# Adaptive layer-norm transformer layer with grouped attention and routed mixture-of-experts

A Trainium2 kernel in raw Bass, and a series of changes to it. Each change is traced through the code, then its result is given.

The five engines each run their own instruction stream over four batch rows, and named semaphores order them. In each row the vector, scalar and gpsimd engines normalise and rotate while the tensor engine projects; attention then runs 64 steps of `logits` and `attend`, with `divide(u)` closing each of eight (half, head-group) units and `project_out` and `add_out` forming the residual. The feed-forward part routes tokens on the vector engine and streams 34 weight chunks through the two slots of `w1_ring` and `w2_ring`. The sync engine loads a routed chunk when `chunk_used` shows its slot free, and the tensor engine reads it once `chunk_loaded` reaches the full count. Most vector and gpsimd instructions that depend on earlier ones of the same engine wait through a `Chain` semaphore.

## The inputs

The reference program's inputs, by name, type and shape:

~~~text
L0_attn_x: float32 [4, 1024, 256]
L0_attn_Wq: float32 [256, 256]
L0_attn_Wk: float32 [256, 64]
L0_attn_Wv: float32 [256, 64]
L0_attn_Wout: float32 [256, 256]
L0_ffn_gate_w: float32 [64, 256]
L0_ffn_gate_bias: float32 [64]
L0_ffn_w1: float32 [64, 64, 256]
L0_ffn_w2: float32 [64, 256, 64]
L0_ffn_shared_up: float32 [256, 256]
L0_ffn_shared_down: float32 [256, 256]
L0_c: float32 [4, 256]
L0_wmod: float32 [256, 1536]
~~~

## The kernel

This version passes the check below.

~~~python
from contextlib import ExitStack
import numpy as np
import concourse.bass as bass
from concourse import mybir
F32 = mybir.dt.float32
BF16 = mybir.dt.bfloat16
ALU = mybir.AluOpType
ACT = mybir.ActivationFunctionType
AX = mybir.AxisListType
P = 128
B, T, C = 4, 1024, 256
NT = T // P
CK = C // P
NH, NKV, HD = 16, 4, 16
G = NH // NKV
NQK = NH + NKV
QKV = (NH + 2 * NKV) * HD
HALF = HD // 2
PARTS = 6
KS = PARTS * HD
E, NG, TOPG, TOPK = 64, 8, 4, 6
EG = E // NG
EI = 64
SH = 256
RSF = 2.5
TH = 512
NTH = T // TH
TPH = TH // P
HB = 4
NHB = NT // HB
NSH = SH // P
NCH = E * EI // P
NQ = NSH + NCH
MODS = (0, 1, 3, 4)
STEPS = NTH * NKV * NT
MASKED, SENTINEL, CHOSEN = -3.0e38, -3.2e38, 3.0e38
LN_EPS, RMS_EPS, SUM_EPS = 1e-5, 1e-6, 1e-20
def hold(eng, held, sem, value):
    eng.wait_ge(sem, value)
    eng.sem_inc(held, 1)
class Chain:
    def __init__(self, eng, sem, held, base=0, row=None, per=0):
        self.eng, self.sem, self.held, self.base, self.row, self.per = eng, sem, held, base, row, per
        self.n = 0
    def add(self, ins):
        ins.then_inc(self.sem, 1)
        self.n += 1
    def settle(self, apart=False):
        k = self.base + self.n
        if self.row is not None:
            k = self.row * self.per + k
        if apart:
            hold(self.eng, self.held, self.sem, k)
        else:
            self.eng.wait_ge(self.sem, k)
    def step(self, ins, apart=False):
        self.add(ins)
        self.settle(apart)
DVE_ROW = 156
POOL_ROW = 12
def adaln_layer(nc, x, cT, wmod, wq, wk, wv, wout, gate_w, gate_bias, w1, w2, up, down, cos, sin,
                eye, before, out):
    wT = nc.dram_tensor("gate_weights_T", [E, T], F32, kind="Internal").ap()
    with ExitStack() as ctx:
        def sb(name, shape, dt=F32):
            return ctx.enter_context(nc.sbuf_tensor(name, shape, dt))
        def sem(name):
            return ctx.enter_context(nc.semaphore(name))
        psum = ctx.enter_context(nc.psum_tensor("psum", [P, 8, 512], F32))
        ident = sb("ident", [P, P])
        ident_b = sb("ident_b", [P, P], BF16)
        cos_sb, sin_sb = sb("cos_sb", [P, NT, HALF]), sb("sin_sb", [P, NT, HALF])
        before_sb = sb("before_sb", [P, NG, NG])
        bias_sb = sb("bias_sb", [P, E])
        wqkv_sb = sb("wqkv_sb", [P, CK, QKV])
        wout_sb = sb("wout_sb", [P, NKV, C])
        gate_sb = sb("gate_sb", [P, CK, E])
        minus_half = sb("minus_half", [P, 2 * NT])
        c_sb = sb("c_sb", [P, CK, B])
        silu = sb("silu", [P, CK, B])
        modcol = sb("modcol", [P, len(MODS) * CK, B])
        modrow = sb("modrow", [P, 2, B, C])
        xs = sb("xs", [P, B * NT, C])
        stats = sb("stats", [P, NT, 6])
        mv = sb("mv", [P, NT, 2])
        rstd = sb("rstd", [P, NT])
        curmod = sb("curmod", [P, len(MODS) * CK])
        xn = sb("xn", [P, NT, C])
        hT = sb("hT", [P, CK, T])
        qkv = sb("qkv", [P, HB, QKV])
        squares = sb("squares", [P, NH * HD])
        ssq = sb("ssq", [P, NT, 2])
        rrms = sb("rrms", [P, NT, 2])
        rope = [sb(f"rope{i}", [P, HB, NQK, HALF]) for i in range(4)]
        rot = sb("rot", [P, HB, NQK, HD])
        rest = sb("rest", [P, HB, NQK, HD])
        stack = sb("stack", [P, HB, NQK, PARTS, HD], BF16)
        QT = sb("QT", [KS, NH, T], BF16)
        KT = sb("KT", [KS, NKV, T], BF16)
        V1 = sb("V1", [P, NT, NKV, 2 * HD])
        probs = sb("probs", [P, 3, G, TH])
        o_sb = sb("o_sb", [P, 2, TH])
        o_den = sb("o_den", [P, TH])
        encT = sb("encT", [P, NKV, T])
        gated_y = sb("gated_y", [P, 2, C])
        w1_ring = sb("w1_ring", [P, 2, CK, P])
        w2_ring = sb("w2_ring", [P, 2, C])
        flat = probs[:, :, :, :].rearrange("p a g t -> p (a g t)")
        wmod_sb = flat[:, 0:CK * 6 * C].rearrange("p (k n) -> p k n", k=CK)
        siluB = flat[:, CK * 6 * C:CK * 6 * C + CK * B * P].rearrange("p (k b n) -> p k b n", k=CK, b=B)
        gw_ring = flat[:, 0:2 * T].rearrange("p (s t) -> p s t", s=2)
        hid = flat[:, 2 * T:4 * T].rearrange("p (s g t) -> p s g t", s=2, g=NTH)
        relu_w = flat[:, 4 * T:5 * T].rearrange("p (g t) -> p g t", g=NTH)
        wT_sb = encT[0:E, 0, :]
        rowtmp = encT[:, 0:2, :].rearrange("p a t -> p (a t)")
        rflat = rot[:, :, :, :].rearrange("p a h d -> p (a h d)")
        scores = rflat[:, 0:NT * E]
        sbias = rflat[:, NT * E:2 * NT * E]
        VW = E + 2
        restf = rest[:, :, :, :].rearrange("p a h d -> p (a h d)")
        cand = restf[:, 0:NT * VW].rearrange("p (t v) -> p t v", t=NT)
        wdense = restf[:, NT * VW:NT * (VW + E)].rearrange("p (t e) -> p t e", t=NT)
        tmp = [r[:, :, :, :].rearrange("p a h d -> p (a h d)") for r in rope]
        x_loaded = sem("x_loaded")
        w_loaded = sem("w_loaded")
        wmod_loaded = sem("wmod_loaded")
        zeros_set = sem("zeros_set")
        dve_chain = sem("dve_chain")
        pool_chain = sem("pool_chain")
        held = sem("held")
        held_pool = sem("held_pool")
        held_sp = sem("held_sp")
        held_pe = sem("held_pe")
        consts_set = sem("consts_set")
        silu_exp = sem("silu_exp")
        silu_ready = sem("silu_ready")
        mod_cols = sem("mod_cols")
        mod_rows = sem("mod_rows")
        mod_done = sem("mod_done")
        stats_ready = sem("stats_ready")
        rstd_ready = sem("rstd_ready")
        xn_ready = sem("xn_ready")
        xnT_ready = sem("xnT_ready")
        hT_ready = sem("hT_ready")
        qkv_psum = sem("qkv_psum")
        qkv_copied = sem("qkv_copied")
        squares_ready = sem("squares_ready")
        rrms_ready = sem("rrms_ready")
        rot_done = sem("rot_done")
        parts_ready = sem("parts_ready")
        q_stacked = sem("q_stacked")
        k_stacked = sem("k_stacked")
        v_ready = sem("v_ready")
        stackT_psum = sem("stackT_psum")
        stackT_dve = sem("stackT_dve")
        stackT_act = sem("stackT_act")
        logits_ready = sem("logits_ready")
        exp_done = sem("exp_done")
        pv_done = sem("pv_done")
        o_copied = sem("o_copied")
        enc_ready = sem("enc_ready")
        y_psum = sem("y_psum")
        y_read = sem("y_read")
        logit_psum = sem("logit_psum")
        escore = sem("escore")
        w_ready = sem("w_ready")
        wT_psum = sem("wT_psum")
        wT_copied = sem("wT_copied")
        wT_stored = sem("wT_stored")
        chunk_loaded = [sem(f"chunk_loaded{s}") for s in range(2)]
        gw_loaded = [sem(f"gw_loaded{s}") for s in range(2)]
        h_psum = sem("h_psum")
        weighted = sem("weighted")
        hid_ready = sem("hid_ready")
        chunk_used = sem("chunk_used")
        row_done = sem("row_done")
        stored = sem("stored")
        block = ctx.enter_context(nc.Block())
        @block.sync
        def _(sp):
            sp.dma_start(c_sb[:, :, :], cT.rearrange("(k p) b -> p k b", p=P)).then_inc(wmod_loaded, 16)
            sp.dma_start(wmod_sb, wmod.rearrange("(k p) n -> p k n", p=P)).then_inc(wmod_loaded, 16)
            sp.dma_start(ident[:, :], eye).then_inc(w_loaded, 16)
            sp.dma_start(cos_sb[:, :, :], cos.rearrange("(t p) f -> p t f", p=P)).then_inc(w_loaded, 16)
            sp.dma_start(sin_sb[:, :, :], sin.rearrange("(t p) f -> p t f", p=P)).then_inc(w_loaded, 16)
            sp.dma_start(before_sb[:, :, :], before.unsqueeze(0).broadcast_to([P, NG, NG])).then_inc(w_loaded, 16)
            sp.dma_start(bias_sb[:, :], gate_bias.unsqueeze(0).broadcast_to([P, E])).then_inc(w_loaded, 16)
            sp.dma_start(wqkv_sb[:, :, 0:C], wq.rearrange("(k p) n -> p k n", p=P)).then_inc(w_loaded, 16)
            sp.dma_start(wqkv_sb[:, :, C:C + 64], wk.rearrange("(k p) n -> p k n", p=P)).then_inc(w_loaded, 16)
            sp.dma_start(wqkv_sb[:, :, C + 64:QKV], wv.rearrange("(k p) n -> p k n", p=P)).then_inc(w_loaded, 16)
            sp.dma_start(gate_sb[:, :, :], gate_w.rearrange("(k p) e -> p k e", p=P)).then_inc(w_loaded, 16)
            sp.wait_ge(zeros_set, 1)
            wo = wout.rearrange("(k g h) c -> g h k c", k=NKV, g=G)
            for g in range(G):
                sp.dma_start(wout_sb[32 * g:32 * g + HD, :, :], wo[g]).then_inc(w_loaded, 16)
            with sp.Fori(0, B) as b:
                sp.dma_start(xs[:, bass.ds(b * NT, NT), :],
                             x[bass.ds(b * T, T), :].rearrange("(t p) c -> p t c", p=P)).then_inc(x_loaded, 16)
                hold(sp, held_sp, x_loaded, b * 16 + 16)
                for q in range(NSH):
                    sp.dma_start(w1_ring[:, q, :, :],
                                 up[:, q * P:(q + 1) * P].rearrange("(k p) n -> p k n", p=P)
                                 ).then_inc(chunk_loaded[q], 16)
                    sp.dma_start(w2_ring[:, q, :], down[q * P:(q + 1) * P, :]).then_inc(chunk_loaded[q], 16)
                hold(sp, held_sp, wT_copied, b + 1)
                sp.dma_start(wT, wT_sb).then_inc(wT_stored, 16)
                hold(sp, held_sp, wT_stored, b * 16 + 16)
                with sp.Fori(0, NCH // 2) as i:
                    for j in range(2):
                        hold(sp, held_sp, chunk_used, b * NQ + i * 2 + (j + 1))
                        sp.dma_start(w1_ring[:, j, :, :],
                                     w1[:, bass.ds(i * 2 * P + j * P, P)].rearrange("(k p) n -> p k n", p=P)
                                     ).then_inc(chunk_loaded[j], 16)
                        sp.dma_start(w2_ring[:, j, :], w2[bass.ds(i * 2 * P + j * P, P), :]
                                     ).then_inc(chunk_loaded[j], 16)
                        for k in range(2):
                            src = wT[bass.ds(i * 4 + (2 * j + k), 1), :].broadcast_to([EI, T])
                            sp.dma_start(gw_ring[EI * k:EI * k + EI, j, :], src).then_inc(gw_loaded[j], 16)
                for h in range(2):
                    hold(sp, held_sp, row_done, b * 2 + (h + 1))
                    n = NT // 2
                    sp.dma_start(out[bass.ds(b * T + h * (T // 2), T // 2), :].rearrange("(t p) c -> p t c", p=P),
                                 xs[:, bass.ds(b * NT + h * n, n), :]).then_inc(stored, 16)
                hold(sp, held_sp, stored, b * 32 + 32)
        @block.tensor
        def _(pe):
            def psum_b(k):
                return psum[:, k, :].bitcast(BF16)
            pe.wait_ge(wmod_loaded, 32)
            pe.wait_ge(silu_ready, 1)
            for m, mod in enumerate(MODS):
                for k in range(CK):
                    o = psum[:, 0, (m * CK + k) * B:(m * CK + k + 1) * B]
                    for c in range(CK):
                        mm = pe.matmul(o, wmod_sb[:, c, mod * C + k * P:mod * C + (k + 1) * P], silu[:, c, :],
                                       start=(c == 0), stop=(c == CK - 1))
            mm.then_inc(mod_cols, 1)
            for r, mod in enumerate((2, 5)):
                for b in range(B):
                    o = psum[:, 1 + r * 2 + b // 2, (b % 2) * C:(b % 2 + 1) * C]
                    for c in range(CK):
                        mm = pe.matmul(o, siluB[:, c, b, :], wmod_sb[:, c, mod * C:(mod + 1) * C],
                                       start=(c == 0), stop=(c == CK - 1))
            mm.then_inc(mod_rows, 1)
            pe.wait_ge(w_loaded, 16 * 13)
            pe.wait_ge(consts_set, 1)
            pe.wait_ge(mod_done, 1)
            with pe.Fori(0, B) as b:
                def norm_transposes(which, i):
                    n = which * NT + i
                    pe.wait_ge(xn_ready, b * 2 * NT + (n + 1))
                    if i >= 2:
                        pe.wait_ge(hT_ready, b * 2 * NT + (n - 1))
                    for k in range(CK):
                        mm = pe.transpose(psum[:, i % 2, k * P:(k + 1) * P], xn[:, i, k * P:(k + 1) * P], ident[:, :])
                    mm.then_inc(xnT_ready, 1)
                def project(i):
                    pe.wait_ge(hT_ready, b * 2 * NT + (i + 1))
                    if i >= 2:
                        pe.wait_ge(qkv_copied, b * NT + (i - 1))
                    for k in range(CK):
                        mm = pe.matmul(psum[:, 2 + i % 2, 0:QKV], hT[:, k, i * P:(i + 1) * P], wqkv_sb[:, k, :],
                                       start=(k == 0), stop=(k == CK - 1))
                    mm.then_inc(qkv_psum, 1)
                def stack_transposes(hb):
                    for ii in range(HB):
                        i = hb * HB + ii
                        for part in range(3):
                            if ii == 0 and part == 0:
                                pe.wait_ge(q_stacked, b * NHB + (hb + 1))
                                pe.wait_ge(parts_ready, b * NHB + (hb + 1))
                            if ii == 0 and part == 2:
                                pe.wait_ge(k_stacked, b * NHB + (hb + 1))
                            if i >= 1:
                                if part == 1:
                                    pe.wait_ge(stackT_act, b * NT + i)
                                elif part == 0:
                                    pe.wait_ge(stackT_dve, b * 2 * NT + (2 * i - 1))
                                else:
                                    pe.wait_ge(stackT_dve, b * 2 * NT + 2 * i)
                            n = 8 if part < 2 else NKV
                            for h in range(n):
                                mm = pe.transpose(psum_b(4 + part)[0:KS, h * P:(h + 1) * P],
                                                  stack[:, ii, part * 8 + h, :, :].rearrange("p a d -> p (a d)"),
                                                  ident_b[:, :])
                            mm.then_inc(stackT_psum, 1)
                for hb in range(NHB):
                    for i in range(hb * HB, (hb + 1) * HB):
                        norm_transposes(0, i)
                        project(i)
                    stack_transposes(hb)
                def logits(st, pair):
                    th, kv, s = st // (NKV * NT), st // NT % NKV, st % NT
                    n = 2 * st + pair
                    if n >= 3:
                        pe.wait_ge(exp_done, b * 2 * STEPS + (n - 2))
                    for k in range(2):
                        mm = pe.matmul(psum[:, 2 * (n % 3) + k, :], KT[:, kv, s * P:(s + 1) * P],
                                       QT[:, kv * G + 2 * pair + k, th * TH:(th + 1) * TH], start=True, stop=True)
                    mm.then_inc(logits_ready, 1)
                def attend(st):
                    kv, s = st // NT % NKV, st % NT
                    pe.wait_ge(exp_done, b * 2 * STEPS + (2 * st + 2))
                    if s == 0 and st >= NT:
                        pe.wait_ge(o_copied, b * NTH * NKV + st // NT)
                    for g in range(G):
                        mm = pe.matmul(psum[32 * g:32 * g + 32, 6, :], V1[:, s, kv, :], probs[:, st % 3, g, :],
                                       start=(s == 0), stop=(s == NT - 1))
                    mm.then_inc(pv_done, 1)
                def project_out(i):
                    pe.wait_ge(enc_ready, b * NTH * NKV + (i // TPH + 1) * NKV)
                    if i >= 1:
                        pe.wait_ge(y_read, b * NT + i)
                    for kv in range(NKV):
                        mm = pe.matmul(psum[:, 7, (i % 2) * C:(i % 2 + 1) * C], encT[:, kv, i * P:(i + 1) * P],
                                       wout_sb[:, kv, :], start=(kv == 0), stop=(kv == NKV - 1))
                    mm.then_inc(y_psum, 1)
                pe.wait_ge(stackT_act, b * NT + NT)
                pe.wait_ge(stackT_dve, b * 2 * NT + 2 * NT)
                pe.wait_ge(v_ready, b * NHB + NHB)
                for st in range(STEPS + 1):
                    if st < STEPS:
                        logits(st, 0)
                        logits(st, 1)
                    if st >= 1:
                        attend(st - 1)
                    r = st - NKV * NT - 3
                    if r >= 0 and r < TPH:
                        project_out(r)
                for i in range(TPH, NT):
                    project_out(i)
                for i in range(NT):
                    norm_transposes(1, i)
                for i in range(NT):
                    pe.wait_ge(hT_ready, b * 2 * NT + (NT + i + 1))
                    for k in range(CK):
                        mm = pe.matmul(psum[:, 2, i * E:(i + 1) * E], hT[:, k, i * P:(i + 1) * P], gate_sb[:, k, :],
                                       start=(k == 0), stop=(k == CK - 1))
                mm.then_inc(logit_psum, 1)
                def up_chunk(slot, first, row_q, chunks_before):
                    for g in range(NTH):
                        if not first:
                            pe.wait_ge(hid_ready, row_q * 2 + (g - 1))
                        if g == 0:
                            pe.wait_ge(chunk_loaded[slot], chunks_before * 32 + 32)
                        for k in range(CK):
                            mm = pe.matmul(psum[:, g, :], w1_ring[:, slot, k, :], hT[:, k, g * TH:(g + 1) * TH],
                                           start=(k == 0), stop=(k == CK - 1))
                        mm.then_inc(h_psum, 1)
                def down_chunk(slot, first, row_q):
                    for i in range(NT):
                        if i % TPH == 0:
                            pe.wait_ge(hid_ready, row_q * 2 + (i // TPH + 1))
                        mm = pe.matmul(psum[:, 4 + i // 2, (i % 2) * C:(i % 2 + 1) * C],
                                       hid[:, slot, i // TPH, (i % TPH) * P:(i % TPH + 1) * P], w2_ring[:, slot, :],
                                       start=(first and i % 2 == 0), stop=True, skip_group_check=True)
                    mm.then_inc(chunk_used, 1)
                PER_SLOT = NQ // 2
                up_chunk(0, True, b * NQ, b * PER_SLOT)
                up_chunk(1, False, b * NQ + 1, b * PER_SLOT)
                down_chunk(0, True, b * NQ)
                hold(pe, held_pe, w_ready, b + 1)
                for i in range(NT):
                    mm = pe.transpose(psum[0:E, 2 + i // TPH, (i % TPH) * P:(i % TPH + 1) * P],
                                      wdense[:, i, :], ident[:, :])
                mm.then_inc(wT_psum, 1)
                with pe.Fori(0, NCH // 2) as i:
                    for j in range(2):
                        up_chunk(j, False, b * NQ + i * 2 + (NSH + j), b * PER_SLOT + i + 1)
                        down_chunk(1 - j, False, b * NQ + i * 2 + (NSH + j - 1))
                down_chunk(1, False, b * NQ + (NQ - 1))
        @block.scalar
        def _(act):
            act.wait_ge(wmod_loaded, 32)
            act.activation(silu[:, :, :], c_sb[:, :, :], ACT.Exp, scale=-1.0).then_inc(silu_exp, 1)
            with act.Fori(0, B) as b:
                def modulate(which, i):
                    n = which * NT + i
                    act.wait_ge(xnT_ready, b * 2 * NT + (n + 1))
                    if i == 0:
                        act.wait_ge(stats_ready, b * 2 + (which + 1))
                    for k in range(CK):
                        m = 2 * which * CK + k
                        a = act.activation(hT[:, k, i * P:(i + 1) * P], psum[:, i % 2, k * P:(k + 1) * P], ACT.Identity,
                                           bias=curmod[:, m:m + 1], scale=curmod[:, m + CK:m + CK + 1])
                    a.then_inc(hT_ready, 1)
                for hb in range(NHB):
                    for ii in range(HB):
                        modulate(0, hb * HB + ii)
                    for ii in range(HB):
                        i = hb * HB + ii
                        act.wait_ge(qkv_copied, b * NT + (i + 1))
                        act.activation(squares[:, 0:NH * HD], qkv[:, ii, 0:NH * HD], ACT.Square,
                                       accum_out=ssq[:, i, 0:1]).then_inc(squares_ready, 1)
                        act.wait_ge(squares_ready, b * 2 * NT + (2 * i + 1))
                        act.activation(squares[:, 0:NKV * HD], qkv[:, ii, NH * HD:NQK * HD], ACT.Square,
                                       accum_out=ssq[:, i, 1:2]).then_inc(squares_ready, 1)
                        act.wait_ge(squares_ready, b * 2 * NT + (2 * i + 2))
                    act.wait_ge(parts_ready, b * NHB + (hb + 1))
                    for src, dst in ((0, 1), (0, 3), (5, 2)):
                        a = act.activation(stack[:, :, 0:NH, dst, :], stack[:, :, 0:NH, src, :], ACT.Copy)
                    a.then_inc(q_stacked, 1)
                    for ii in range(HB):
                        i = hb * HB + ii
                        act.wait_ge(stackT_psum, b * 3 * NT + (3 * i + 2))
                        act.activation(QT[:, 8:16, i * P:(i + 1) * P],
                                       psum[:, 5, :].bitcast(BF16)[0:KS, :].rearrange("p (h t) -> p h t", h=8),
                                       ACT.Copy).then_inc(stackT_act, 1)
                for st in range(STEPS):
                    for pair in range(2):
                        n = 2 * st + pair
                        act.wait_ge(logits_ready, b * 2 * STEPS + (n + 1))
                        if st >= 3 and pair == 0:
                            act.wait_ge(pv_done, b * STEPS + (st - 2))
                        act.activation(probs[:, st % 3, 2 * pair:2 * pair + 2, :], psum[:, 2 * (n % 3):2 * (n % 3) + 2, :],
                                       ACT.Exp).then_inc(exp_done, 1)
                for i in range(NT):
                    modulate(1, i)
                act.wait_ge(logit_psum, b + 1)
                act.activation(scores, psum[:, 2, :], ACT.Exp, scale=-1.0).then_inc(escore, 1)
        @block.gpsimd
        def _(pool):
            pool.memset(wout_sb[:, :, :], 0.0).then_inc(zeros_set, 1)
            pool.memset(V1[:, :, :, HD:2 * HD], 1.0)
            pool.memset(minus_half[:, :], -0.5).then_inc(consts_set, 1)
            pool.wait_ge(consts_set, 1)
            with pool.Fori(0, B) as b:
                ch = Chain(pool, pool_chain, held_pool, 0, b, POOL_ROW)
                def rstd_of(which):
                    hold(pool, held_pool, stats_ready, b * 2 + (which + 1))
                    ch.step(pool.tensor_scalar(rstd[:, :], mv[:, :, 1], LN_EPS, None, ALU.add))
                    pool.tensor_tensor(rstd[:, :], rstd[:, :], minus_half[:, 0:NT], ALU.pow).then_inc(rstd_ready, 1)
                rstd_of(0)
                for hb in range(NHB):
                    t = slice(hb * HB, (hb + 1) * HB)
                    hold(pool, held_pool, squares_ready, b * 2 * NT + (hb + 1) * 2 * HB)
                    ch.add(pool.tensor_scalar(rrms[:, t, 0], ssq[:, t, 0], 1.0 / (NH * HD), RMS_EPS, ALU.mult, ALU.add))
                    ch.step(pool.tensor_scalar(rrms[:, t, 1], ssq[:, t, 1], 1.0 / (NKV * HD), RMS_EPS, ALU.mult, ALU.add))
                    ch.step(pool.tensor_tensor(rrms[:, t, :], rrms[:, t, :],
                                               minus_half[:, 0:2 * HB].rearrange("p (t k) -> p t k", k=2), ALU.pow),
                            apart=True)
                    pool.tensor_scalar(rrms[:, t, 0], rrms[:, t, 0], HD ** -0.5, None, ALU.mult).then_inc(rrms_ready, 1)
                    pool.tensor_copy(V1[:, t, :, 0:HD],
                                     qkv[:, :, NQK * HD:QKV].rearrange("p t (k d) -> p t k d", k=NKV)).then_inc(v_ready, 1)
                    hold(pool, held_pool, parts_ready, b * NHB + (hb + 1))
                    for src, dst in ((0, 2), (0, 4)):
                        ch.add(pool.tensor_copy(stack[:, :, NH:NQK, dst, :], stack[:, :, NH:NQK, src, :]))
                    ch.settle(apart=True)
                    pool.tensor_copy(stack[:, :, NH:NQK, 1, :], stack[:, :, NH:NQK, 5, :]).then_inc(k_stacked, 1)
                rstd_of(1)
                assert ch.n == POOL_ROW
        @block.vector
        def _(dve):
            su = Chain(dve, dve_chain, held)
            dve.wait_ge(silu_exp, 1)
            su.step(dve.tensor_scalar(silu[:, :, :], silu[:, :, :], 1.0, None, ALU.add))
            su.step(dve.reciprocal(silu[:, :, :], silu[:, :, :]))
            su.step(dve.tensor_tensor(silu[:, :, :], silu[:, :, :], c_sb[:, :, :], ALU.mult))
            su.add(dve.tensor_copy(siluB.rearrange("p k b n -> p (k b) n"),
                                   silu[:, :, :].rearrange("p k b -> p (k b)").unsqueeze(2).broadcast_to([P, CK * B, P])))
            dve.wait_ge(w_loaded, 16 * 13)
            su.add(dve.tensor_copy(ident_b[:, :], ident[:, :]))
            su.settle()
            dve.sem_inc(silu_ready, 1)
            dve.wait_ge(mod_cols, 1)
            su.step(dve.tensor_copy(modcol[:, :, :].rearrange("p m b -> p (m b)"), psum[:, 0, 0:len(MODS) * CK * B]))
            for m in (1, 3):
                v = modcol[:, m * CK:(m + 1) * CK, :]
                su.add(dve.tensor_scalar(v, v, 1.0, None, ALU.add))
            dve.wait_ge(mod_rows, 1)
            for r in range(2):
                row = modrow[:, r, :, :].rearrange("p b c -> p (b c)")
                half = rowtmp[:, r * B * C:(r + 1) * B * C]
                for a, n in ((0, half.shape[1] // 2), (1, half.shape[1] // 2)):
                    hs, rs = half[:, a * n:(a + 1) * n], row[:, a * n:(a + 1) * n]
                    g = psum[:, 1 + 2 * r + a, :]
                    su.step(dve.tensor_scalar(hs, g, 0.0, 2.0, ALU.is_ge, ALU.mult))
                    su.step(dve.tensor_scalar(hs, hs, -1.0, None, ALU.add))
                    su.step(dve.tensor_tensor(rs, hs, g, ALU.mult))
                    su.step(dve.scalar_tensor_tensor(out=rs, in0=rs, scalar=0.25, in1=hs, op0=ALU.max, op1=ALU.mult))
            dve_setup = su.n
            dve.sem_inc(mod_done, 1)
            with dve.Fori(0, B) as b:
                ch = Chain(dve, dve_chain, held, dve_setup, b, DVE_ROW)
                def xrow(i):
                    return xs[:, bass.ds(b * NT + i, 1), :].squeeze(1)
                def normalise(which):
                    for i in range(NT):
                        ch.add(dve.bn_stats(stats[:, i, :], xrow(i)))
                    ch.settle(apart=True)
                    if which == 0:
                        ch.add(dve.tensor_copy(curmod[:, :], modcol[:, :, bass.ds(b, 1)].squeeze(2)))
                    for i in range(NT):
                        ch.add(dve.bn_aggr(mv[:, i, :], stats[:, i, :]))
                    ch.settle()
                    dve.sem_inc(stats_ready, 1)
                    dve.wait_ge(rstd_ready, b * 2 + (which + 1))
                    for i in range(NT):
                        dve.tensor_scalar(xn[:, i, :], xrow(i), mv[:, i, 0:1], rstd[:, i:i + 1],
                                          ALU.subtract, ALU.mult).then_inc(xn_ready, 1)
                hold(dve, held, x_loaded, b * 16 + 16)
                normalise(0)
                for hb in range(NHB):
                    for ii in range(HB):
                        i = hb * HB + ii
                        dve.wait_ge(qkv_psum, b * NT + (i + 1))
                        if hb and ii == 0:
                            dve.wait_ge(v_ready, b * NHB + hb)
                        dve.tensor_copy(qkv[:, ii, :], psum[:, 2 + i % 2, 0:QKV]).then_inc(qkv_copied, 1)
                    dve.wait_ge(rrms_ready, b * NHB + (hb + 1))
                    for ii in range(HB):
                        i = hb * HB + ii
                        q, k = qkv[:, ii, 0:NH * HD], qkv[:, ii, NH * HD:NQK * HD]
                        ch.add(dve.tensor_scalar(q, q, rrms[:, i, 0:1], None, ALU.mult))
                        ch.add(dve.tensor_scalar(k, k, rrms[:, i, 1:2], None, ALU.mult))
                    ch.settle()
                    v = qkv[:, :, 0:NQK * HD].rearrange("p t (h d) -> p t h d", h=NQK)
                    cs = cos_sb[:, hb * HB:(hb + 1) * HB, :].unsqueeze(2).broadcast_to([P, HB, NQK, HALF])
                    sn = sin_sb[:, hb * HB:(hb + 1) * HB, :].unsqueeze(2).broadcast_to([P, HB, NQK, HALF])
                    for n, (part, tab) in enumerate(((0, cs), (1, sn), (1, cs), (0, sn))):
                        ch.add(dve.tensor_tensor(rope[n][:, :, :, :], v[:, :, :, part * HALF:(part + 1) * HALF], tab,
                                                 ALU.mult))
                    ch.settle()
                    ch.add(dve.tensor_tensor(rot[:, :, :, 0:HALF], rope[0][:, :, :, :], rope[1][:, :, :, :], ALU.subtract))
                    ch.step(dve.tensor_tensor(rot[:, :, :, HALF:HD], rope[2][:, :, :, :], rope[3][:, :, :, :], ALU.add))
                    if hb:
                        dve.wait_ge(stackT_psum, b * 3 * NT + hb * HB * 3)
                    part = [stack[:, :, :, k, :] for k in range(PARTS)]
                    r3, s3 = rot[:, :, :, :], rest[:, :, :, :]
                    ch.step(dve.tensor_copy(part[0], r3))
                    ch.step(dve.tensor_tensor(s3, r3, part[0], ALU.subtract))
                    ch.step(dve.tensor_copy(part[5], s3))
                    ch.add(dve.tensor_tensor(stack[:, :, 0:NH, 4, :], rest[:, :, 0:NH, :], stack[:, :, 0:NH, 5, :],
                                             ALU.subtract))
                    ch.step(dve.tensor_tensor(stack[:, :, NH:NQK, 3, :], rest[:, :, NH:NQK, :],
                                              stack[:, :, NH:NQK, 5, :], ALU.subtract))
                    dve.sem_inc(parts_ready, 1)
                    for ii in range(HB):
                        i = hb * HB + ii
                        dve.wait_ge(stackT_psum, b * 3 * NT + (3 * i + 1))
                        dve.tensor_copy(QT[:, 0:8, i * P:(i + 1) * P],
                                        psum[:, 4, :].bitcast(BF16)[0:KS, :].rearrange("p (h t) -> p h t", h=8)
                                        ).then_inc(stackT_dve, 1)
                        dve.wait_ge(stackT_psum, b * 3 * NT + (3 * i + 3))
                        dve.tensor_copy(KT[:, :, i * P:(i + 1) * P],
                                        psum[:, 6, :].bitcast(BF16)[0:KS, 0:NKV * P].rearrange("p (h t) -> p h t", h=NKV)
                                        ).then_inc(stackT_dve, 1)
                def divide(u):
                    th, kv = u // NKV, u % NKV
                    dve.wait_ge(pv_done, b * STEPS + (u + 1) * NT)
                    dve.tensor_copy(o_sb[:, u % 2, :], psum[:, 6, :]).then_inc(o_copied, 1)
                    hold(dve, held, o_copied, b * NTH * NKV + (u + 1))
                    ch.step(dve.stream_shuffle(o_den[:, :], o_sb[:, u % 2, :], [HD] * 32))
                    ch.step(dve.reciprocal(o_den[:, :], o_den[:, :]))
                    dve.tensor_tensor(encT[:, kv, th * TH:(th + 1) * TH], o_sb[:, u % 2, :], o_den[:, :],
                                      ALU.mult).then_inc(enc_ready, 1)
                def add_out(i):
                    dve.wait_ge(y_psum, b * NT + (i + 1))
                    dve.tensor_tensor(gated_y[:, i % 2, :], psum[:, 7, (i % 2) * C:(i % 2 + 1) * C],
                                      modrow[:, 0, bass.ds(b, 1), :].squeeze(1), ALU.mult).then_inc(y_read, 1)
                    dve.wait_ge(y_read, b * NT + (i + 1))
                    ch.add(dve.tensor_tensor(xrow(i), xrow(i), gated_y[:, i % 2, :], ALU.add))
                for u in range(NTH * NKV):
                    if u == NKV:
                        for i in range(TPH):
                            add_out(i)
                    divide(u)
                for i in range(TPH, NT):
                    add_out(i)
                ch.settle(apart=True)
                normalise(1)
                dve.wait_ge(escore, b + 1)
                ch.step(dve.tensor_scalar(scores, scores, 1.0, None, ALU.add))
                ch.step(dve.reciprocal(scores, scores))
                sc3 = scores.rearrange("p (t e) -> p t e", t=NT)
                sb3 = sbias.rearrange("p (t e) -> p t e", t=NT)
                ch.step(dve.tensor_tensor(sb3, sc3, bias_sb[:, :].unsqueeze(1).broadcast_to([P, NT, E]), ALU.add))
                sg = sbias.rearrange("p (g e) -> p g e", e=EG)
                hi = tmp[0][:, 0:NT * NG * 4].rearrange("p (g e) -> p g e", e=4)
                lo = tmp[1][:, 0:NT * NG * 4].rearrange("p (g e) -> p g e", e=4)
                ch.add(dve.tensor_tensor(hi, sg[:, :, 0:4], sg[:, :, 4:8], ALU.max))
                ch.step(dve.tensor_tensor(lo, sg[:, :, 0:4], sg[:, :, 4:8], ALU.min))
                for w, off in ((2, 0), (1, 256)):
                    mn = tmp[2][:, off:off + NT * NG * w].rearrange("p (g e) -> p g e", e=w)
                    mx = tmp[2][:, 128 + off:128 + off + NT * NG * w].rearrange("p (g e) -> p g e", e=w)
                    hi2 = tmp[3][:, off:off + NT * NG * w].rearrange("p (g e) -> p g e", e=w)
                    lo2 = tmp[3][:, 128 + off:128 + off + NT * NG * w].rearrange("p (g e) -> p g e", e=w)
                    ch.add(dve.tensor_tensor(hi2, hi[:, :, 0:w], hi[:, :, w:2 * w], ALU.max))
                    ch.add(dve.tensor_tensor(mn, hi[:, :, 0:w], hi[:, :, w:2 * w], ALU.min))
                    ch.step(dve.tensor_tensor(mx, lo[:, :, 0:w], lo[:, :, w:2 * w], ALU.max))
                    ch.step(dve.tensor_tensor(lo2, mn, mx, ALU.max))
                    hi, lo = hi2, lo2
                gs = tmp[2][:, 512:576]
                ch.step(dve.tensor_tensor(gs, hi.squeeze(2), lo.squeeze(2), ALU.add))
                gs2 = gs.rearrange("p (t g) -> p t g", t=NT)
                vi = gs2.unsqueeze(3).broadcast_to([P, NT, NG, NG])
                vj = gs2.unsqueeze(2).broadcast_to([P, NT, NG, NG])
                above = tmp[0][:, 0:512].rearrange("p (t i j) -> p t i j", t=NT, i=NG)
                equal = tmp[1][:, 0:512].rearrange("p (t i j) -> p t i j", t=NT, i=NG)
                ch.add(dve.tensor_tensor(above, vj, vi, ALU.is_gt))
                ch.step(dve.tensor_tensor(equal, vj, vi, ALU.is_equal))
                ch.step(dve.tensor_tensor(equal, equal, before_sb[:, :, :].unsqueeze(1).broadcast_to([P, NT, NG, NG]),
                                          ALU.mult))
                ch.step(dve.tensor_tensor(above, above, equal, ALU.add))
                pen = tmp[3][:, 512:576].rearrange("p (t g) -> p t g", t=NT)
                ch.step(dve.tensor_reduce(pen, above, AX.X, ALU.add))
                ch.step(dve.tensor_scalar(pen, pen, TOPG - 0.5, MASKED, ALU.is_ge, ALU.mult))
                ch.add(dve.tensor_tensor(cand[:, :, 0:E].rearrange("p t (g e) -> p t g e", g=NG),
                                         sbias.rearrange("p (t g e) -> p t g e", t=NT, g=NG),
                                         pen.unsqueeze(3).broadcast_to([P, NT, NG, EG]), ALU.add))
                ch.step(dve.memset(cand[:, :, E:VW], SENTINEL), apart=True)
                best = tmp[0][:, 512:512 + NT * 8].rearrange("p (t k) -> p t k", t=NT)
                for i in range(NT):
                    ch.add(dve.max(best[:, i, :], cand[:, i, 0:E]))
                ch.settle()
                ch.step(dve.memset(best[:, :, TOPK:8], SENTINEL), apart=True)
                for i in range(NT):
                    ch.add(dve.match_replace(cand[:, i, :], best[:, i, :], cand[:, i, :], CHOSEN))
                ch.settle()
                ch.step(dve.scalar_tensor_tensor(out=wdense, in0=cand[:, :, 0:E], scalar=0.5 * CHOSEN, in1=sc3,
                                                 op0=ALU.is_ge, op1=ALU.mult))
                total = tmp[1][:, 512:512 + NT]
                ch.step(dve.tensor_reduce(total, wdense, AX.X, ALU.add))
                ch.step(dve.tensor_scalar(total, total, SUM_EPS, None, ALU.add))
                ch.step(dve.reciprocal(total, total))
                ch.step(dve.tensor_tensor(wdense, wdense, total.unsqueeze(2).broadcast_to([P, NT, E]), ALU.mult))
                ch.step(dve.tensor_scalar(wdense, wdense, RSF, None, ALU.mult))
                dve.sem_inc(w_ready, 1)
                def hidden(slot, row_q, weights):
                    for g in range(NTH):
                        dve.wait_ge(h_psum, row_q * 2 + (g + 1))
                        if weights is None:
                            a = dve.tensor_scalar(relu_w[:, g, :], psum[:, g, :], 0.0, None, ALU.max)
                        else:
                            if g == 0:
                                dve.wait_ge(gw_loaded[slot], weights)
                            a = dve.scalar_tensor_tensor(out=relu_w[:, g, :], in0=psum[:, g, :], scalar=0.0,
                                                         in1=gw_ring[:, slot, g * TH:(g + 1) * TH],
                                                         op0=ALU.max, op1=ALU.mult)
                        a.then_inc(weighted, 1)
                    for g in range(NTH):
                        dve.wait_ge(weighted, row_q * 2 + (g + 1))
                        dve.scalar_tensor_tensor(out=hid[:, slot, g, :], in0=psum[:, g, :], scalar=0.0,
                                                 in1=relu_w[:, g, :], op0=ALU.max, op1=ALU.mult).then_inc(hid_ready, 1)
                hidden(0, b * NQ, None)
                hidden(1, b * NQ + 1, None)
                dve.wait_ge(wT_psum, b + 1)
                dve.tensor_copy(wT_sb, psum[0:E, 2:4, :].rearrange("p a t -> p (a t)")).then_inc(wT_copied, 1)
                with dve.Fori(0, NCH // 2) as i:
                    for j in range(2):
                        q = b * NQ + i * 2 + (NSH + j)
                        dve.wait_ge(chunk_used, q - 1)
                        hidden(j, q, b * (NCH // 2 * 32) + i * 32 + 32)
                dve.wait_ge(chunk_used, b * NQ + NQ)
                for h in range(2):
                    for i in range(h * NT // 2, (h + 1) * NT // 2):
                        ch.step(dve.tensor_tensor(gated_y[:, i % 2, :], psum[:, 4 + i // 2, (i % 2) * C:(i % 2 + 1) * C],
                                                  modrow[:, 1, bass.ds(b, 1), :].squeeze(1), ALU.mult))
                        ch.add(dve.tensor_tensor(xrow(i), xrow(i), gated_y[:, i % 2, :], ALU.add))
                    ch.settle()
                    dve.sem_inc(row_done, 1)
                assert ch.n == DVE_ROW
def _rotary_tables():
    fraction = np.arange(0, HD, 2, dtype=np.float32) / np.float32(HD)
    timescale = np.float32(10000.0) ** fraction
    angle = np.arange(T, dtype=np.float32)[:, None] * (np.float32(1.0) / timescale)[None, :]
    return np.cos(angle).astype(np.float32), np.sin(angle).astype(np.float32)
def kernel(L0_attn_x, L0_attn_Wq, L0_attn_Wk, L0_attn_Wv, L0_attn_Wout, L0_ffn_gate_w, L0_ffn_gate_bias,
           L0_ffn_w1, L0_ffn_w2, L0_ffn_shared_up, L0_ffn_shared_down, L0_c, L0_wmod):
    import concourse.bacc as bacc
    from concourse.bass_utils import run_bass_kernel_spmd
    cos, sin = _rotary_tables()
    arrays = {
        "x": np.asarray(L0_attn_x).reshape(B * T, C),
        "cT": np.asarray(L0_c).T,
        "wmod": L0_wmod,
        "wq": L0_attn_Wq, "wk": L0_attn_Wk, "wv": L0_attn_Wv, "wout": L0_attn_Wout,
        "gate_w": np.asarray(L0_ffn_gate_w).T,
        "gate_bias": L0_ffn_gate_bias,
        "w1": np.asarray(L0_ffn_w1).reshape(E * EI, C).T,
        "w2": np.asarray(L0_ffn_w2).transpose(0, 2, 1).reshape(E * EI, C),
        "up": np.asarray(L0_ffn_shared_up).T,
        "down": np.asarray(L0_ffn_shared_down).T,
        "cos": cos, "sin": sin,
        "eye": np.eye(P, dtype=np.float32),
        "before": np.tril(np.ones((NG, NG), np.float32), -1),
    }
    arrays = {f"in_{k}": np.ascontiguousarray(v) for k, v in arrays.items()}
    nc = bacc.Bacc("TRN2", target_bir_lowering=False, num_devices=1)
    args = [nc.dram_tensor(k, v.shape, mybir.dt.from_np(v.dtype), kind="ExternalInput").ap()
            for k, v in arrays.items()]
    args.append(nc.dram_tensor("out", (B * T, C), F32, kind="ExternalOutput").ap())
    adaln_layer(nc, *args)
    r = run_bass_kernel_spmd(nc, [arrays], core_ids=[0])
    return r.results[0]["out"].reshape(B, T, C)
~~~

## The check

Each version is built for the chip and then run in the instruction-level simulator with its race detector on. The run must end, and the outputs must be finite and agree with the reference within bounds. A version can fail by a data race (a PSUM bank conflict among them), a semaphore race, a deadlock, NaN or inf, wrong values, a read of memory that it has not written, or a refusal by the build. The simulator fills memory that was never written with NaN and refuses most reads of bytes that still belong to an earlier tile.

## Change 1, to the kernel above

~~~diff
--- before.py
+++ after.py
@@ -99,7 +99,7 @@
         KT = sb("KT", [KS, NKV, T], BF16)
         V1 = sb("V1", [P, NT, NKV, 2 * HD])
         probs = sb("probs", [P, 3, G, TH])
-        o_sb = sb("o_sb", [P, 2, TH])
+        o_sb = sb("o_sb", [P, TH])
         o_den = sb("o_den", [P, TH])
         encT = sb("encT", [P, NKV, T])
         gated_y = sb("gated_y", [P, 2, C])
@@ -198,6 +198,7 @@
                              x[bass.ds(b * T, T), :].rearrange("(t p) c -> p t c", p=P)).then_inc(x_loaded, 16)
                 hold(sp, held_sp, x_loaded, b * 16 + 16)
                 for q in range(NSH):
+                    hold(sp, held_sp, chunk_used, b * NQ)
                     sp.dma_start(w1_ring[:, q, :, :],
                                  up[:, q * P:(q + 1) * P].rearrange("(k p) n -> p k n", p=P)
                                  ).then_inc(chunk_loaded[q], 16)
@@ -548,11 +549,11 @@
                 def divide(u):
                     th, kv = u // NKV, u % NKV
                     dve.wait_ge(pv_done, b * STEPS + (u + 1) * NT)
-                    dve.tensor_copy(o_sb[:, u % 2, :], psum[:, 6, :]).then_inc(o_copied, 1)
+                    dve.tensor_copy(o_sb[:, :], psum[:, 6, :]).then_inc(o_copied, 1)
                     hold(dve, held, o_copied, b * NTH * NKV + (u + 1))
-                    ch.step(dve.stream_shuffle(o_den[:, :], o_sb[:, u % 2, :], [HD] * 32))
+                    ch.step(dve.stream_shuffle(o_den[:, :], o_sb[:, :], [HD] * 32))
                     ch.step(dve.reciprocal(o_den[:, :], o_den[:, :]))
-                    dve.tensor_tensor(encT[:, kv, th * TH:(th + 1) * TH], o_sb[:, u % 2, :], o_den[:, :],
+                    dve.tensor_tensor(encT[:, kv, th * TH:(th + 1) * TH], o_sb[:, :], o_den[:, :],
                                       ALU.mult).then_inc(enc_ready, 1)
                 def add_out(i):
                     dve.wait_ge(y_psum, b * NT + (i + 1))
@@ -561,10 +562,10 @@
                     dve.wait_ge(y_read, b * NT + (i + 1))
                     ch.add(dve.tensor_tensor(xrow(i), xrow(i), gated_y[:, i % 2, :], ALU.add))
                 for u in range(NTH * NKV):
+                    divide(u)
                     if u == NKV:
                         for i in range(TPH):
                             add_out(i)
-                    divide(u)
                 for i in range(TPH, NT):
                     add_out(i)
                 ch.settle(apart=True)
~~~

The change makes `o_sb` a single buffer, adds a `hold` on `chunk_used` before the loads of the shared chunks, and moves `divide(u)` ahead of the `add_out` calls at `u == NKV`. Two things are to be checked: whether each `divide` finishes reading `o_sb` before the next overwrites it, and whether `pv_done` can reach the count `divide(NKV)` awaits while `project_out` waits on `y_read`.

`divide(u)` issues four vector instructions: the `tensor_copy` into `o_sb[:, :]`, `stream_shuffle`, `reciprocal`, and a `tensor_tensor` that reads `o_sb` and increments only `enc_ready`. The chain's last wait covers the `reciprocal`. Between the `tensor_tensor` of `divide(0)` and the `tensor_copy` of `divide(1)` stands only the wait for `pv_done` at 16. Those 16 `attend` calls wait on `exp_done` and `o_copied`, never on `enc_ready`. The Trainium skill's VectorE page lets an instruction that is not held start before earlier ones have finished. So `divide(1)` overwrites all of `o_sb` with nothing to show that `divide(0)` has read it: a data race.

`divide(NKV)` awaits `pv_done` at 40, which `attend(39)` supplies at `st` 40. At `st` 36 the tensor engine has issued `attend(35)` and enters `project_out(1)`, which needs `y_read` at 1. `add_out(0)` gives that only after `divide(4)`. This circle is a second fault, but `divide(1)` races three units earlier.

Verdict: it fails with a data race.

Result: the version failed with a data race.

~~~text
RaceCondition: Single-core race (core 0)
WRITE(o_sb) without proper synchronization with prior op READ(o_sb) which is DVE instruction #115, but this WRITE is only synchronized with DVE instructions through #114.
Prior Instruction I-3157 : DVE TensorTensor wait:S[dve_chain]>=R[DVE_tmp_3154] out=[dt.float32@encT_set:[[4096, 128], [1, 512]]] in=[dt.float32@o_sb_set:[[512, 128], [1, 512]], dt.float32@o_den_set:[[512, 128], [1, 512]]] op=AluOpType.mult  update:S[enc_ready]++1
Current Instruction I-3161 : DVE TensorCopy wait:S[pv_done]>=R[DVE_tmp_3158] out=[dt.float32@o_sb_set:[[512, 128], [1, 512]]] in=[dt.float32@psum_set+3072:[[4096, 128], [1, 512]]]  update:S[o_copied]++1
~~~

## Change 2, to the kernel above

This one passes the check and is taken as given; a later change starts from it.

~~~diff
--- before.py
+++ after.py
@@ -31,6 +31,9 @@
 NSH = SH // P
 NCH = E * EI // P
 NQ = NSH + NCH
+RING = 4
+UNROLL = RING
+FREE = 2
 MODS = (0, 1, 3, 4)
 STEPS = NTH * NKV * NT
 MASKED, SENTINEL, CHOSEN = -3.0e38, -3.2e38, 3.0e38
@@ -198,6 +201,7 @@
                              x[bass.ds(b * T, T), :].rearrange("(t p) c -> p t c", p=P)).then_inc(x_loaded, 16)
                 hold(sp, held_sp, x_loaded, b * 16 + 16)
                 for q in range(NSH):
+                    hold(sp, held_sp, chunk_used, b * NQ)
                     sp.dma_start(w1_ring[:, q, :, :],
                                  up[:, q * P:(q + 1) * P].rearrange("(k p) n -> p k n", p=P)
                                  ).then_inc(chunk_loaded[q], 16)
~~~

## Change 3, on top of change 2

~~~diff
--- before.py
+++ after.py
@@ -201,7 +201,6 @@
                              x[bass.ds(b * T, T), :].rearrange("(t p) c -> p t c", p=P)).then_inc(x_loaded, 16)
                 hold(sp, held_sp, x_loaded, b * 16 + 16)
                 for q in range(NSH):
-                    hold(sp, held_sp, chunk_used, b * NQ)
                     sp.dma_start(w1_ring[:, q, :, :],
                                  up[:, q * P:(q + 1) * P].rearrange("(k p) n -> p k n", p=P)
                                  ).then_inc(chunk_loaded[q], 16)
~~~

The change removes the sync engine's hold on `chunk_used` at `b * NQ` before the shared-chunk loads and leaves the rest as it was. Two things are to be checked: whether the remaining waits through `row_done` and `stored` order the previous row's last reads of `w1_ring` and `w2_ring` before these loads, and whether `chunk_loaded` has settled at the previous row's total when they increment it.

Row b's shared loads follow, in the sync engine's stream, the previous row's hold on `stored`. Those stores were issued after `row_done`, which the vector engine raises after `dve.wait_ge(chunk_used, b * NQ + NQ)` and after settling the additions behind it. The last of the row's 34 `chunk_used` increments sits on the final matmul of `down_chunk(1, False, b * NQ + (NQ - 1))`. The Trainium skill's TensorE page states that matmuls complete in program order, so every earlier read of `w1_ring` and `w2_ring` is finished too. Row 0 has no earlier reader.

Each slot receives 17 chunks a row, one shared and 16 from the inner loop, at 2 × 16 each: 544. The row's last `up_chunk` on a slot passes `b * PER_SLOT + 16`, so it waits for `(17b + 16) * 32 + 32`, which is 544(b + 1). That wait precedes the final `down_chunk`. So `chunk_loaded` stands at the full row total when the next row's loads begin to add, and the next `up_chunk` asks for that total plus 32.

Verdict: it passes the check.

Result: the version passed the check.

## Change 4, to the kernel above

~~~diff
--- before.py
+++ after.py
@@ -198,6 +198,7 @@
                              x[bass.ds(b * T, T), :].rearrange("(t p) c -> p t c", p=P)).then_inc(x_loaded, 16)
                 hold(sp, held_sp, x_loaded, b * 16 + 16)
                 for q in range(NSH):
+                    hold(sp, held_sp, chunk_used, b * NQ)
                     sp.dma_start(w1_ring[:, q, :, :],
                                  up[:, q * P:(q + 1) * P].rearrange("(k p) n -> p k n", p=P)
                                  ).then_inc(chunk_loaded[q], 16)
~~~

The change adds, before each pair of shared-chunk loads, a hold of the sync engine on `chunk_used` at `b * NQ`. Two things are to be checked: whether the `down_chunk` calls of one row raise `chunk_used` by exactly `NQ`, and whether the tensor engine can reach that count in every row, the first included, without waiting for a load that the hold delays.

`NCH` is 64 × 64 / 128 = 32 and `NSH` is 2, so `NQ` is 34. Each `down_chunk` carries one `mm.then_inc(chunk_used, 1)` after its eight matmuls. A row calls it once before the inner loop, twice in each of 16 trips, and once at the end: 1 + 32 + 1 = 34. After b rows the count is `b * NQ`, the value held on.

In row 0 the threshold is 0, which the initial count meets. In a later row the last 34 counts belong to row b-1, whose ring and `gw_ring` loads the sync engine issued in its previous iteration, before this hold. It also passed that row's hold on `stored`, whose stores come after `dve.wait_ge(chunk_used, b * NQ + NQ)`, so the count is already complete. Nor can it run ahead: `down_chunk(0, True, b * NQ)` stands behind `up_chunk(1, False, b * NQ + 1, b * PER_SLOT)`, which waits for the load issued after the second hold. Both holds therefore see exactly `b * NQ` and pass.

Verdict: it passes the check.

Result: the version passed the check.
